# A change to a kernel

A Trainium2 kernel in raw Bass. Each change is traced through the code before it is run; then its result is given, and at the end why.

## The inputs

From the reference program:

~~~python
kernel_name = 'mk_seq_postln_d2_jaxref_r8_d3d2a6'
~~~

The reference program's inputs, by name, type and shape:

~~~text
L0_attn_x: float32 [2, 512, 512]
L0_attn_w_qkv: float32 [512, 768]
L0_attn_w_o: float32 [512, 512]
L0_ffn_bases: int8 [4, 512, 512]
L0_ffn_alphas: float32 [4, 512, 1]
L1_attn_in_proj_w: float32 [18560, 512]
L1_attn_conv_w: float32 [10240, 1, 4]
L1_attn_conv_b: float32 [10240]
L1_attn_dt_bias: float32 [128]
L1_attn_A_log: float32 [128]
L1_attn_D: float32 [128]
L1_attn_norm_w: float32 [8192]
L1_attn_out_w: float32 [512, 8192]
L1_ffn_base_W: float32 [512, 512]
L1_ffn_gate_W: float32 [28, 512]
L1_ffn_lora_A: float32 [28, 8, 512]
L1_ffn_lora_B: float32 [28, 512, 8]
~~~

## The kernel

This version passes the check below. Parts that the changes do not touch are left out, as marked.

~~~python
from contextlib import ExitStack
import numpy as np
import concourse.bass as bass
from concourse import mybir
F32 = mybir.dt.float32
F32R = mybir.dt.float32r
BF16 = mybir.dt.bfloat16
I8 = mybir.dt.int8
U32 = mybir.dt.uint32
ALU = mybir.AluOpType
ACT = mybir.ActivationFunctionType
AX_X = mybir.AxisListType.X
P = 128
SEQS, SEQ, DIM = 2, 512, 512
CHUNKS = SEQS * SEQ // P
CPS = SEQ // P
KT = DIM // P
# ... lines 18 to 24 left out
SSM_HEADS, HEAD_P, STATE, GROUPS, TAPS = 128, 64, 128, 8, 4
INNER = SSM_HEADS * HEAD_P
UNIT_HEADS = SSM_HEADS // GROUPS // 2
# ... lines 28 to 30 left out
STEPS = 2 * CHUNKS
# ... lines 32 to 39 left out
    def sb(self, name, shape, dt=F32, side=None):
        return self.ctx.enter_context(self.nc.sbuf_tensor(name, shape, dt, side=side))
    def ps(self, name, shape, dt=F32):
        return self.ctx.enter_context(self.nc.psum_tensor(name, shape, dt))
    def sem(self, name):
        return self.ctx.enter_context(self.nc.semaphore(name))
def wait(eng, sem, value):
    if not (isinstance(value, int) and value <= 0):
        eng.wait_ge(sem, value)
# ... lines 49 to 52 left out
def over(ap, n):
    p, a = ap.shape
    return ap.unsqueeze(2).to_broadcast([p, a, n])
# ... lines 56 to 64 left out
def attention(nc, d, keep):
    with ExitStack() as ctx:
# ... lines 67 to 116 left out
        k_done, exp_done, pv_done = n.sem("key_scores"), n.sem("exp_done"), n.sem("pv_done")
# ... lines 118 to 154 left out
        with nc.Block() as block:
# ... lines 156 to 170 left out
            def _(pe):
# ... lines 172 to 191 left out
                def flip_q(b, par, j):
                    for c in range(CPS):
                        src = qs[:, par, c, 2 * j:2 * j + 2].rearrange("p h n -> p (h n)")
                        last = pe.transpose(pF[0:ROWS, b, c * P:(c + 1) * P], src.bitcast(F32), ident[:])
                    last.then_inc(f_done, 1)
                def flip_k(b, par):
                    for c in range(CPS):
                        src = ks[:, par, c].rearrange("p u n -> p (u n)")
                        last = pe.transpose(pF[0:ROWS, b, c * P:(c + 1) * P], src.bitcast(F32), ident[:])
                    last.then_inc(f_done, 1)
                def flip_max(b):
                    for c in range(CPS):
                        src = mx[:, c].rearrange("p j n -> p (j n)")[:, 0:68]
# ... lines 205 to 289 left out
            def _(act):
                def empty_projection(c):
                    act.wait_ge(proj_done, c + 1)
                    src = (pF if c < CPS else pKO)[:, 2 * (c % 2):2 * (c % 2) + 2].rearrange("p a n -> p (a n)")
# ... lines 294 to 335 left out
            def _(dve):
# ... lines 337 to 369 left out
                def columns(it):
                    dve.wait_ge(*out_of(it, AHEAD[-1]))
                    at = mx[:, :, :, 0:4].rearrange("p c j (h two) -> p (c j) h two", two=2)
                    src = top[:].rearrange("p c (j h) -> p (c j) h", h=2)
# ... lines 374 to 407 left out
            def _(pool):
# ... lines 409 to 435 left out
                def rotate(it, par):
                    if isinstance(it, int):
                        src = qkv[:, it]
                    else:
                        src = qkv[:, bass.ds(it, 1)].rearrange("p a c n -> p (a c) n")
# ... lines 441 to 483 left out
        self.first = [("x", j, 0) for j in range(UT)] + [("bc", 0, 0), ("bc", 0, 1), ("bc", 1, 0)]
# ... lines 485 to 515 left out
            return sems["cb"], g * CHUNKS + event[1] + 1
# ... lines 517 to 533 left out
class Front:
# ... lines 535 to 545 left out
        self.cumB = n.sb("cum_all", [P, UNIT_HEADS, P])
        self.tab = n.sb("tables_in", [P, 2, 3, CHUNKS, 2 * UNIT_HEADS])
# ... lines 548 to 551 left out
        self.in_staged, self.in_cum, self.in_tables = n.sem("in_staged"), n.sem("in_cum"), n.sem("in_tables")
# ... lines 553 to 569 left out
        first = (g + ahead) * 2 * UNIT_HEADS
# ... lines 571 to 578 left out
    def cums(self, sp, cum_rows, g, k, ahead=0):
# ... lines 580 to 582 left out
    def exps(self, sp, exp_rows, dst, sem, g, k):
# ... lines 584 to 604 left out
    def activate(self, act, event, index, par):
        kind, j, b = event
        act.wait_ge(self.taps, (TAPS - 1) * (index + 1))
        if kind == "x":
            dst, src = tile_of(self.X, b, j), self.conv[:, par].rearrange("p (q t) -> p q t", t=P)
        else:
            dst, src = self.BC[:, j, b * SEQ:(b + 1) * SEQ], self.conv[:, par]
# ... lines 612 to 637 left out
class Ahead:
# ... lines 639 to 658 left out
        self.stats_done, self.var_done, self.rstd_done = n.sem("stats4"), n.sem("var4"), n.sem("rstd4")
# ... lines 660 to 666 left out
        for i, (lo, hi) in enumerate(self.HALVES):
            sp.dma_start(self.lora[0:hi - lo, i], w[lo:hi, :]).then_inc(self.in_b4, 16)
    def high_part(self, act, k):
        act.wait_ge(self.in_w4[k], 16)
        act.activation(self.high[k], self.raw[k], ACT.Copy).then_inc(self.w4_high, 1)
    def low_part(self, pool, k, gate_done):
# ... lines 673 to 675 left out
        pool.tensor_tensor(self.low[k], self.raw[k], self.high[k].bitcast(F32), ALU.subtract).then_inc(self.w4_low, 1)
    def moments(self, dve, i, src):
        dve.bn_stats(self.stats[:, i % 2], src).then_inc(self.stats_done, 1)
        dve.wait_ge(self.stats_done, 2 * i + 1)
        dve.bn_aggr(self.mv[:, i], self.stats[:, i % 2]).then_inc(self.stats_done, 1)
        dve.wait_ge(self.stats_done, 2 * i + 2)
        dve.tensor_scalar(self.mv[:, i, 1:2], self.mv[:, i, 1:2], EPS, None, ALU.add).then_inc(self.var_done, 1)
# ... lines 683 to 685 left out
    def norm(self, dve, i, dst, sem):
        dve.wait_ge(self.rstd_done, i + 1)
        dve.tensor_scalar(dst, dst, self.mv[:, i, 0:1], self.rstd[:, i:i + 1], ALU.subtract, ALU.mult).then_inc(sem, 1)
def layer0_tail(nc, d, keep):
    with ExitStack() as ctx:
# ... lines 691 to 702 left out
        head_small = n.sb("head_small", [P, 4])
# ... lines 704 to 708 left out
            aT = n1.sb("srcT", [P, 2, 2, KT, P], F32R)
        dt = n.sb("dt", [P, SEQS * SEQ])
# ... lines 711 to 718 stand in the diff
        in_dt, in_head = n.sem("in_dt"), n.sem("in_head")
        const2 = n.sem("const2")
        flipped, flip_out, mm_done, sum_done = n.sem("flipped"), n.sem("flip_out"), n.sem("mm_done"), n.sem("sum_done")
        stats_done, var_done, rstd_done, norm_done = n.sem("stats_done"), n.sem("var_done"), n.sem("rstd_done"), n.sem("norm2_done")
        high2, w_dt_high, w_dt_low = n.sem("src_high"), n.sem("w_dt_high_done"), n.sem("w_dt_low_done")
        w_lin_high, w_lin_low = n.sem("w_lin_high"), n.sem("w_lin_low")
        dt_done, soft, scan = n.sem("dt_done"), n.sem("softplus_steps"), n.sem("decay_steps")
# ... lines 726 to 728 left out
        def source(stage, c, k):
            if stage == 0:
                b, cc = divmod(c, CPS)
# ... lines 732 to 734 left out
        with nc.Block() as block:
            @block.sync
            def _(sp):
                sp.dma_start(w_dt[:], d["w_dt"]).then_inc(in_dt, 16)
                sp.dma_start(head_small[:, 0:2], d["head_small"]).then_inc(in_head, 16)
# ... lines 740 to 754 left out
                for i in (0, 1):
                    sp.wait_ge(th_out, (i + 1) * CHUNKS)
                    sp.dma_start(keep["table_dram"][:, i], tables[:, i]).then_inc(to_dram, 16)
                sp.dma_start(keep["last_dram"], tables[P - 1:P, 0]).then_inc(to_dram, 16)
# ... lines 759 to 767 left out
            def _(pe):
                fills = 0
                def flip(stage, c):
# ... lines 771 to 773 left out
                    wait(pe, flip_out, fills - 1)
                    for k in range(KT):
                        last = pe.transpose(pT[:, fills % 2, k * P:(k + 1) * P], source(stage, c, k), ident[:])
                    last.then_inc(flipped, 1)
                    fills += 1
                def product(stage, c):
                    i = stage * CHUNKS + c
                    pe.wait_ge(flip_out, i + 1)
# ... lines 782 to 794 left out
                def channels(lo, hi):
                    for i in range(lo, hi):
                        wait(pe, front.taps, (TAPS - 1) * (i - 1))
                        front.project(pe, PLAN.first[i], i % 2, 0, 0)
                pe.wait_ge(flip_out, 3 * CHUNKS)
# ... lines 800 to 802 left out
                for b in range(SEQS):
                    cols = slice(b * SEQ, (b + 1) * SEQ)
                    split_product(pe, pD[:, b], [lambda k, w=w: w[:, k] for w in (dt_high, dt_low)],
                                  [lambda k, x=x: x[:, k, cols] for x in (x_high, x_low)], KT).then_inc(dt_done, 1)
                channels(2, BEFORE_TABLES)
# ... lines 808 to 817 stand in the diff
            def _(act):
                for i in range(3 * CHUNKS):
                    if 2 <= i < 2 + KT:
                        act.activation(w_parts[1][0][:, i - 2], wq_t[:, i - 2], ACT.Copy).then_inc(w_lin_high, 1)
                    if i == CHUNKS:
                        act.wait_ge(in_dt, 16)
                        act.activation(dt_high[:], w_dt[:], ACT.Copy).then_inc(w_dt_high, 1)
                    act.wait_ge(flipped, i + 1)
                    src = pT[:, i % 2].rearrange("p (k t) -> p k t", k=KT)
# ... lines 827 to 832 left out
                    act.activation(dst, src, ACT.Copy).then_inc(high2, 1)
# ... lines 834 to 845 left out
                act.activation(dt[:], both, ACT.Identity, bias=head_small[:, 0:1]).then_inc(soft, 1)
                act.wait_ge(soft, 1)
                act.activation(dabs[:], dt[:], ACT.Abs).then_inc(soft, 1)
                act.wait_ge(soft, 2)
                act.activation(dabs[:], dabs[:], ACT.Exp, scale=-1.0).then_inc(soft, 1)
# ... lines 851 to 865 stand in the diff
                for i in range(BEFORE_TABLES, len(PLAN.first) + 1):
                    channel(i)
            @block.vector
# ... lines 869 to 875 stand in the diff
                    dve.wait_ge(mm_done, i + 1)
                    wait(dve, norm_done, i - CHUNKS + 1)
                    dve.tensor_tensor(dst[:, c], pM[:, i % 2], res[:, c], ALU.add).then_inc(sum_done, 1)
                    dve.wait_ge(sum_done, i + 1)
                    dve.bn_stats(stats[:, i % 2], dst[:, c]).then_inc(stats_done, 1)
                    dve.wait_ge(stats_done, 2 * i + 1)
                    dve.bn_aggr(mv[:, i], stats[:, i % 2]).then_inc(stats_done, 1)
                    dve.wait_ge(stats_done, 2 * i + 2)
                    dve.tensor_scalar(ve[:, i:i + 1], mv[:, i, 1:2], EPS, None, ALU.add).then_inc(var_done, 1)
                def norm(i):
                    stage, c = divmod(i, CHUNKS)
                    dst = x0 if stage == 0 else acc
                    dve.wait_ge(rstd_done, i + 1)
                    dve.tensor_scalar(dst[:, c], dst[:, c], mv[:, i, 0:1], rstd[:, i:i + 1],
                                      ALU.subtract, ALU.mult).then_inc(norm_done, 1)
                def low_part(i):
# ... lines 892 to 898 left out
                    dve.tensor_tensor(low, pT[:, i % 2].rearrange("p (k t) -> p k t", k=KT), high.bitcast(F32),
                                      ALU.subtract).then_inc(flip_out, 1)
# ... lines 901 to 951 left out
class Experts:
# ... lines 953 to 958 left out
        self.pT, self.pB, self.pS, self.pH = banks
# ... lines 960 to 980 left out
        self.flipped, self.flip_out = n.sem("flipped4"), n.sem("flip_out4")
# ... lines 982 to 1008 left out
        for i, (lo, hi) in enumerate(self.ahead.HALVES):
# ... lines 1010 to 1012 left out
        for i, (lo, hi) in enumerate(self.ahead.HALVES):
# ... lines 1014 to 1041 left out
        for i, (lo, hi) in enumerate(self.ahead.HALVES):
# ... lines 1043 to 1058 left out
    def choose(self, dve, c):
# ... lines 1060 to 1076 left out
        dve.tensor_scalar(self.gates[:, par, 0], self.iota[:], p[:, 0:1], p[:, 5:6], ALU.is_equal, ALU.mult).then_inc(self.pick_steps, 1)
        then(dve.tensor_scalar(self.gates[:, par, 1], self.iota[:], p[:, 1:2], p[:, 6:7], ALU.is_equal, ALU.mult), 9)
        dve.scalar_tensor_tensor(self.gates[:, par, 0], self.gates[:, par, 0], 1.0, self.gates[:, par, 1],
                                 ALU.mult, ALU.add).then_inc(self.gate_sum, 1)
        dve.wait_ge(self.gate_sum, c + 1)
        wait(dve, self.hflip, c - 1)
        dve.scalar_tensor_tensor(self.h[:, par].rearrange("p (e r) -> p e r", r=RANK),
                                 self.side[:, par, EXPERTS:].rearrange("p (e r) -> p e r", r=RANK), LORA_SCALE,
                                 over(self.gates[:, par, 0], RANK), ALU.mult, ALU.mult).then_inc(self.h_done, 1)
    def finish(self, dve, c):
        dve.wait_ge(self.base_done, c + 1)
        dve.tensor_tensor(self.z[:, c], self.pB[:, c % 2], self.x3[:, c], ALU.add).then_inc(self.z_done, 1)
# ... lines 1089 to 1100 left out
def mixer(nc, d, keep, out):
    with ExitStack() as ctx:
# ... lines 1103 to 1105 left out
        X, SG, BC, cumB, tab, skip, p_mix = front.X, front.SG, front.BC, front.cumB, front.tab, front.skip, front.p_mix
# ... lines 1107 to 1109 left out
        cb = n.sb("cb", [P, CHUNKS, P])
        causal = n.sb("causal", [P, P])
        decay = keep["wq_t"][:].rearrange("p k n -> p (k n)").rearrange("p (a h t) -> p a h t", a=2, h=UNIT_HEADS)
# ... lines 1113 to 1119 stand in the diff
        ysq = n.sb("y_squares", [P, UT, P])
        one = n.sb("one_column", [P, 1])
        ssq = n.sb("sum_squares", [P, CHUNKS])
# ... lines 1123 to 1128 left out
        p_gate, p_intra = p_gate_intra[:, 0], p_gate_intra[:, 1]
        p_inter, p_state = p_inter_state[:, 0], p_inter_state[:, 1]
        p_out, p_flip = n.ps("p_out", [P, 512]), n.ps("p_flip", [P, 512])
        in_staged, in_cum, in_tables, in_small = front.in_staged, front.in_cum, front.in_tables, front.in_small
        mix_done, taps, conv_done = front.mix_done, front.taps, front.conv_done
        const3 = n.sem("const3")
# ... lines 1135 to 1146 stand in the diff
        st_done, state_steps, state_done = n.sem("st_done"), n.sem("state_steps"), n.sem("state_done")
        intra_done, y_sum, y_done = n.sem("intra_done"), n.sem("y_sum"), n.sem("y_done")
# ... lines 1149 to 1151 left out
        experts = Experts(nc, n, d, keep, out, (p_inter_state, p_gate_intra, p_mix, p_flip))
# ... lines 1153 to 1161 left out
        def n_feeds(g, k):
            return g * (2 * PER_HALF) + sum(feeds(i % CHUNKS) for i in range(k))
        def n_decays(g, k):
            return g * (2 * SEQS * (CPS - 2)) + sum(feeds(i % CHUNKS) and carries(i % CHUNKS) for i in range(k))
        def step(g, k):
            return g * STEPS + k
# ... lines 1168 to 1174 left out
        with nc.Block() as block:
            @block.sync
            def _(sp):
                def group(g, first, last):
                    for k in range(STEPS):
# ... lines 1180 to 1186 stand in the diff
                            front.exps(sp, keep["exp_rows"], ecum, in_exp, g, k)
                        if first and k == 0:
# ... lines 1189 to 1193 left out
                        if k == 2 and not last:
                            sp.wait_ge(exp_done, step(g, 0) + 1)
                            wait(sp, xskip_done, step(g, 0))
# ... lines 1197 to 1217 left out
                        if last and k == 2 * CHUNKS - 3:
                            sp.wait_ge(out_split, 2 * GROUPS * UT)
                            sp.wait_ge(front.x_w_split, 2 * GROUPS * UT)
# ... lines 1221 to 1227 stand in the diff
            @block.tensor
            def _(pe):
                freed = {"taps": taps, "cb": cb_done}
                def flip_x(g, k):
                    c = k % CHUNKS
                    src = chunk_of(X, c // CPS, c % CPS)
                    wait(pe, flip_out, step(g, k))
                    for j in range(UT):
                        m = pe.transpose(p_flip[:, j * P:(j + 1) * P], src[:, j], ident[:])
                    m.then_inc(flip_done, 1)
                def project_out(g, k):
                    s, half = step(g, k), k // CHUNKS
                    if k % CHUNKS == 0:
                        pe.wait_ge(out_split, (g * 2 + half + 1) * UT)
                    pe.wait_ge(y_split, s + 1)
                    wait(pe, out_free, s)
                    split_product(pe, p_out[:], [lambda j, i=i: yT[:, i, j] for i in range(2)],
                                  [lambda j, i=i: wo[:, i, j] for i in range(2)], UT).then_inc(out_done, 1)
                def square_sums(g, k, dst):
                    s = step(g, k)
# ... lines 1248 to 1254 left out
                def project_gate(s):
                    phase, j = gate_tile(s)
                    unit, b = divmod(phase, SEQS)
# ... lines 1258 to 1263 left out
                def group(g, first, last):
                    for k in range(STEPS):
# ... lines 1266 to 1269 left out
                        before = None if first and k == 0 else (g if k else g - 1, (k - 1) % STEPS)
# ... lines 1271 to 1281 left out
                        if c == 0:
                            if before:
                                project_gate(s)
                                project_out(*before)
# ... lines 1286 to 1297 left out
                        else:
# ... lines 1299 to 1302 left out
                            if carries(c):
                                pe.wait_ge(state_done, n_feeds(g, k))
                                wait(pe, xskip_done, s)
# ... lines 1306 to 1308 left out
                                                  state[:, 2 * j:2 * j + 2].rearrange("p h e -> p (h e)"),
                                                  BC[:, 1, cols], start=True, stop=True)
# ... lines 1311 to 1318 stand in the diff
                                pe.wait_ge(cb_done, g * CHUNKS + c + 1)
                            wait(pe, state_done, n_feeds(g, k))
                            pe.matmul(p_state[:], Btok[:, c], xs[:].rearrange("p h e -> p (h e)"),
                                      start=True, stop=True).then_inc(st_done, 1)
# ... lines 1323 to 1337 stand in the diff
                groups(pe, group)
                pe.wait_ge(ms_read, GROUPS * STEPS - 1)
                experts.flip(pe, 0)
                pe.wait_ge(state_done, n_feeds(GROUPS, 0))
                experts.flip(pe, 1)
                project_out(GROUPS - 1, STEPS - 1)
                pe.wait_ge(flip_out, GROUPS * STEPS)
                square_sums(GROUPS - 1, STEPS - 1, p_flip)
# ... lines 1346 to 1350 left out
            def _(act):
                def gate_high_part(unit, j):
# ... lines 1353 to 1355 left out
                    act.activation(wg[:, 0, j].rearrange("p k n -> p (k n)"), staged[:, j], ACT.Copy).then_inc(gate_high, 1)
                def out_high_part(unit, half):
                    act.wait_ge(in_staged, unit * 32 + 32)
                    for j in range(UT):
                        at_ = UT * (TAPS + 1) + j
                        act.activation(wo[:, 0, j], staged[:, j], ACT.Copy, scale=small[:, half, at_:at_ + 1]).then_inc(out_high, 1)
                for j in range(UT):
# ... lines 1363 to 1371 stand in the diff
                    wait(act, out_done, s)
                    act.activation(yT[:, 0].rearrange("p j t -> p (j t)"), p_intra, ACT.Copy).then_inc(y_high, 1)
                def square_y(g, k):
                    act.wait_ge(y_split, step(g, k) + 1)
                    wait(act, ms_mm, step(g, k))
                    act.activation(ysq[:].rearrange("p j t -> p (j t)"), p_intra, ACT.Square).then_inc(sq_done, 1)
                def keep_half(g, k):
                    act.wait_ge(out_done, step(g, k) + 1)
                    wait(act, acc_done, (g - 1) * CHUNKS + k + 1)
                    act.activation(half_out[:, k % CHUNKS], p_out[:], ACT.Copy).then_inc(out_free, 1)
                def scale_out(g, c):
                    act.wait_ge(out_free, step(g, CHUNKS + c) + 1)
                    act.wait_ge(rms_done, g * CHUNKS + c + 1)
                    act.activation(half_out[:, c], half_out[:, c], ACT.Copy, scale=rms[:, c:c + 1]).then_inc(out_scaled, 1)
# ... lines 1386 to 1403 stand in the diff
                    phase, j = gate_tile(s)
                    act.wait_ge(gate_done, s + AHEAD + 1)
# ... lines 1406 to 1408 left out
                def channels_of(e, index, par, g, k):
                    if e[0] == "x":
                        act.wait_ge(xskip_done, step(g, k) + 1)
# ... lines 1412 to 1414 left out
                def group(g, first, last):
                    for k in range(STEPS):
                        half, c = divmod(k, CHUNKS)
                        s = step(g, k)
                        before = None if first and k == 0 else (g if k else g - 1, (k - 1) % STEPS)
                        target = 1 - half if c >= CPS else half
                        convs = [(i, e) for i, e in enumerate(PLAN.events(g, k, last)) if e[0][0] != "cb"]
# ... lines 1422 to 1427 left out
                        if c == 0:
                            if before:
                                late = [e for e in PLAN.events(*before, False) if e[0][0] != "cb"]
                                for e, _, index in late:
                                    channels_of(e, index, PLAN.conv_parity(before[1], e), *before)
                                square_y(*before)
# ... lines 1434 to 1466 left out
                        if c == CHUNKS - 1:
# ... lines 1468 to 1476 left out
                            if not half:
                                keep_half(*before)
# ... lines 1479 to 1485 left out
                        if before[1] < CHUNKS:
                            keep_half(*before)
# ... lines 1488 to 1503 left out
            def _(dve):
                dve.memset(neg_half[:], -0.5).then_inc(const3, 1)
                dve.memset(one[:], 1.0).then_inc(const3, 1)
                def out_low_part(unit, half):
                    for j in range(UT):
                        at_ = UT * (TAPS + 1) + j
# ... lines 1510 to 1534 stand in the diff
                    dve.tensor_tensor(yT[:, 1].rearrange("p j t -> p (j t)"), p_intra,
                                      yT[:, 0].rearrange("p j t -> p (j t)").bitcast(F32), ALU.subtract).then_inc(y_split, 1)
                def mean_square(g, k, src=p_inter):
                    half, c = divmod(k, CHUNKS)
                    dve.wait_ge(ms_mm, step(g, k) + 1)
                    if half == 0:
                        dve.tensor_copy(ssq[:, c:c + 1], src[:, 0:1]).then_inc(ms_read, 1)
                        return
                    dve.tensor_scalar(mean_sq[:, c, 0:1], src[:, 0:1], ssq[:, c:c + 1], 1.0 / GROUP_W,
                                      ALU.add, ALU.mult).then_inc(ms_read, 1)
                    dve.wait_ge(ms_read, step(g, k) + 1)
                    dve.tensor_scalar(mean_sq[:, c, 1:2], mean_sq[:, c, 0:1], EPS, None, ALU.add).then_inc(ms_done, 1)
                def out_halves(g, k):
                    c = k % CHUNKS
                    dve.wait_ge(out_done, step(g, k) + 1)
                    dve.tensor_tensor(half_out[:, c], p_out[:], half_out[:, c], ALU.add).then_inc(out_free, 1)
                def out_sum(g, c):
                    dve.wait_ge(out_free, step(g, CHUNKS + c) + 1)
# ... lines 1553 to 1555 left out
                    dve.scalar_tensor_tensor(acc[:, c], half_out[:, c], rms[:, c:c + 1], acc[:, c],
                                             ALU.mult, ALU.add).then_inc(acc_done, 1)
                def skip_part(g, k):
                    half, c = divmod(k, CHUNKS)
                    src = chunk_of(X, c // CPS, c % CPS)
                    for j in range(UT):
                        gain = skip[:, g % 2, half, j:j + 1]
                        if carries(c):
                            m = dve.scalar_tensor_tensor(xskip[:, j], src[:, j], gain, p_inter[:, j * P:(j + 1) * P],
                                                         ALU.mult, ALU.add)
                        else:
                            m = dve.tensor_scalar(xskip[:, j], src[:, j], gain, None, ALU.mult)
                    m.then_inc(xskip_done, 1)
                def make_y(g, k):
                    s, c = step(g, k), k % CHUNKS
                    dve.wait_ge(intra_done, s + 1)
                    dve.wait_ge(xskip_done, s + 1)
                    dve.tensor_tensor(p_intra[:], p_intra[:], xskip[:].rearrange("p j t -> p (j t)"),
                                      ALU.add).then_inc(y_sum, 1)
                    dve.wait_ge(sg_done, (s // CPS + 1) * CPS)
                    dve.wait_ge(y_sum, s + 1)
                    tiles = p_intra.rearrange("p (j t) -> p j t", t=P)
                    dve.tensor_tensor(tiles, tiles, chunk_of(SG, c // CPS, c % CPS), ALU.mult).then_inc(y_done, 1)
# ... lines 1579 to 1584 left out
                def group(g, first, last):
                    for k in range(STEPS):
                        half, c = divmod(k, CHUNKS)
                        s = step(g, k)
                        mine = slice(half * UNIT_HEADS, (half + 1) * UNIT_HEADS)
                        events = PLAN.events(g, k, last)
                        before = None if first and k == 0 else (g if k else g - 1, (k - 1) % STEPS)
                        older = None if first and k < 2 else (g if k > 1 else g - 1, (k - 2) % STEPS)
                        if c == 0 and before:
                            y_low_part(*before)
                        if older:
# ... lines 1596 to 1610 stand in the diff
                            nc_ = n_carries(g, k)
                            dve.wait_ge(inter_done, nc_ + 1)
                            dve.wait_ge(in_exp, (nc_ + 1) * 32)
                            dve.tensor_tensor(p_inter[:], p_inter[:], ecum[:].rearrange("p j t -> p (j t)"),
                                              ALU.mult).then_inc(carried_done, 1)
                            dve.wait_ge(carried_done, nc_ + 1)
                            skip_part(g, k)
                            if feeds(c):
                                if k == 1:
                                    dve.wait_ge(exps_done, g + 1)
                                dve.tensor_tensor(state[:], state[:], over(exps[:, 1, c, mine], HEAD_P),
                                                  ALU.mult).then_inc(state_steps, 1)
# ... lines 1623 to 1633 stand in the diff
                            for i, (e, fill, index) in enumerate(events):
                                if e[0] != "cb":
# ... lines 1636 to 1650 left out
                        if feeds(c):
                            nf = n_feeds(g, k)
                            flat = state[:].rearrange("p h e -> p (h e)")
                            dve.wait_ge(st_done, nf + 1)
                            if carries(c):
                                dve.wait_ge(state_steps, n_decays(g, k) + 1)
                                dve.tensor_tensor(flat, p_state[:], flat, ALU.add).then_inc(state_done, 1)
# ... lines 1658 to 1669 left out
                mean_square(GROUPS - 1, STEPS - 1, p_flip)
# ... lines 1671 to 1680 left out
            def _(pool):
# ... lines 1682 to 1685 left out
                def gate_low_part(unit, j):
                    pool.wait_ge(gate_high, unit * UT + j + 1)
# ... lines 1688 to 1693 stand in the diff
                    c = k % CHUNKS
                    pool.wait_ge(ms_done, g * CHUNKS + c + 1)
                    pool.tensor_tensor(rms[:, c:c + 1], mean_sq[:, c, 1:2], neg_half[:], ALU.pow).then_inc(rms_done, 1)
                def add_out(g, c):
                    at_ = g * CHUNKS + c
                    pool.wait_ge(out_scaled, at_ + 1)
                    pool.tensor_tensor(acc[:, c], acc[:, c], half_out[:, c], ALU.add).then_inc(acc_done, 1)
                def sum_squares(s):
                    pool.wait_ge(sq_done, s + 1)
                    pool.tensor_tensor(ysq[:, 0:2], ysq[:, 0:2], ysq[:, 2:4], ALU.add).then_inc(sq_sum, 1)
                    pool.wait_ge(sq_sum, s * 2 + 1)
                    pool.tensor_tensor(ysq[:, 0], ysq[:, 0], ysq[:, 1], ALU.add).then_inc(sq_sum, 1)
                def group(g, first, last):
                    for k in range(STEPS):
                        half, c = divmod(k, CHUNKS)
# ... lines 1709 to 1737 stand in the diff
                            add_out(g, c - 3)
                        if k in (1, 2, 3) and not first:
                            add_out(g - 1, CHUNKS - 4 + k)
# ... lines 1741 to 1752 left out
                inverse_rms(GROUPS - 1, STEPS - 2)
                sum_squares(GROUPS * STEPS - 1)
                inverse_rms(GROUPS - 1, STEPS - 1)
# ... lines 1756 to 1760 left out
def build(nc, d, out):
    cum_rows = nc.dram_tensor("cum_rows", [GROUPS, 2, CHUNKS, UNIT_HEADS * P], F32, kind="Internal").ap()
    exp_rows = nc.dram_tensor("exp_rows", [GROUPS, 2, CHUNKS, UNIT_HEADS * P], F32, kind="Internal").ap()
# ... lines 1764 to 1840 left out
~~~

## The check

Each version is built for the chip and then run in the instruction-level simulator with its race detector on. The run must end, and the outputs must be finite and agree with the reference within bounds. A version can fail by a data race, a semaphore race, a deadlock, NaN or inf, wrong values, a read of memory that it has not written, or a refusal by the build. The simulator fills memory that was never written with NaN and refuses most reads of bytes that still belong to an earlier tile.

## Change 1, to the kernel above

~~~diff
--- before.py
+++ after.py
@@ -711,8 +711,7 @@
         dabs = n.sb("dt_abs", [P, SEQS * SEQ])
         cum = n.sb("cum", [P, SEQS * SEQ])
         tables = n.sb("tables", [P, 2, CHUNKS, SSM_HEADS])
-        cumT, log_dtT = tables[:, 0], tables[:, 1]
-        log_dt = dt
+        cumT, dtT = tables[:, 0], tables[:, 1]
         pT = n.ps("pT2", [P, 2, 512])
         pM = n.ps("pM2", [P, 2, 512])
         pD = n.ps("pD2", [P, 2, 512])
@@ -808,10 +807,8 @@
                 pe.wait_ge(scan, CHUNKS + 1)
                 for i in range(2 * CHUNKS):
                     c = i % CHUNKS
-                    if i == CHUNKS:
-                        pe.wait_ge(soft, 6)
                     wait(pe, th_out, i - 1)
-                    src = (cum if i < CHUNKS else log_dt)[:, c * P:(c + 1) * P]
+                    src = (cum if i < CHUNKS else dt)[:, c * P:(c + 1) * P]
                     pe.transpose(pT[:, i % 2, 0:P], src, ident[:]).then_inc(th_done, 1)
                 channels(BEFORE_TABLES, len(PLAN.first))
             @block.scalar
@@ -851,15 +848,12 @@
                 act.wait_ge(soft, 3)
                 act.activation(head_small[:, 2:3], head_small[:, 1:2], ACT.Exp).then_inc(soft, 1)
                 act.activation(dabs[:], dabs[:], ACT.Ln, bias=1.0).then_inc(soft, 1)
-                act.wait_ge(const2, 3)
-                act.wait_ge(stats_done, 4 * CHUNKS + 1)
-                act.activation(log_dt[:], dt[:], ACT.Ln, bias=head_small[:, 3:4]).then_inc(soft, 1)
                 front.activate(act, PLAN.first[0], 0, 0)
                 for i in range(2, BEFORE_TABLES):
                     channel(i)
                 for i in range(2 * CHUNKS):
                     act.wait_ge(th_done, i + 1)
-                    act.activation((cumT if i < CHUNKS else log_dtT)[:, i % CHUNKS], pT[:, i % 2, 0:P],
+                    act.activation((cumT if i < CHUNKS else dtT)[:, i % CHUNKS], pT[:, i % 2, 0:P],
                                    ACT.Copy).then_inc(th_out, 1)
                 act.wait_ge(scan, CHUNKS + 1)
                 act.activation(dabs[:], cum[:], ACT.Exp).then_inc(exp_rows_done, 1)
@@ -869,7 +863,6 @@
             def _(dve):
                 dve.memset(neg_half[:], -0.5).then_inc(const2, 1)
                 dve.memset(ones[:], 1.0).then_inc(const2, 1)
-                dve.memset(head_small[:, 3:4], 1e-30).then_inc(const2, 1)
                 def residual(i):
                     stage, c = divmod(i, CHUNKS)
                     dst, res = x0 if stage == 0 else acc, x0
@@ -1113,7 +1106,10 @@
         logs = n.sb("end_logs", [P, CHUNKS, 2 * UNIT_HEADS])
         exps = n.sb("group_exps", [P, 2, CHUNKS, 2 * UNIT_HEADS])
         state = n.sb("state", [P, UNIT_HEADS, HEAD_P])
-        xtok = n.sb("x_tokens", [P, 2, UNIT_HEADS, HEAD_P])
+        neg = n.sb("minus_cum", [P, 2, CHUNKS, 2 * UNIT_HEADS])
+        dtend = n.sb("group_dt_end", [P, CHUNKS, 2 * UNIT_HEADS])
+        xtok = n.sb("x_tokens", [P, UNIT_HEADS, HEAD_P])
+        xdt = n.sb("x_dt", [P, UNIT_HEADS, HEAD_P])
         xs = n.sb("x_to_state", [P, UNIT_HEADS, HEAD_P])
         xskip = n.sb("x_skip", [P, UT, P])
         ecum = n.sb("exp_cum", [P, UT, P])
@@ -1135,12 +1131,12 @@
         gate_high, gate_split = n.sem("gate_high"), n.sem("gate_split")
         out_high, out_split = n.sem("out_high"), n.sem("out_split")
         y_high = n.sem("y_high")
-        logs_done, exps_done = n.sem("end_logs_done"), n.sem("exps_done")
-        arg_done, exp_done, decay_done = n.sem("arg_done"), n.sem("decay_exp_done"), n.sem("decay_done")
+        logs_done, exps_done, dtend_done = n.sem("end_logs_done"), n.sem("exps_done"), n.sem("dt_end_done")
+        exp_done, decay_done = n.sem("decay_exp_done"), n.sem("decay_done")
         flip_done, flip_out = n.sem("flip_done"), n.sem("flip_emptied")
         in_exp, y_split = n.sem("in_exp"), n.sem("y_split")
         sq_sum, ms_mm, ms_read = n.sem("squares_summed"), n.sem("ms_product"), n.sem("ms_read")
-        xs_done, xskip_done = n.sem("xs_done"), n.sem("xskip_done")
+        xs_done, xdt_done, xskip_done = n.sem("xs_done"), n.sem("xdt_done"), n.sem("xskip_done")
         gate_done, sg_done = n.sem("gate_done"), n.sem("sg_done")
         cb_done = n.sem("cb_done")
         inter_done, carried_done = n.sem("inter_done"), n.sem("carried_done")
@@ -1180,7 +1176,7 @@
                         half, c = divmod(k, CHUNKS)
                         s = step(g, k)
                         if k + 1 < STEPS or not last:
-                            sp.wait_ge(arg_done, s + 1)
+                            sp.wait_ge(exp_done, s + 1)
                             front.cums(sp, keep["cum_rows"], g, (k + 1) % STEPS, (k + 1) // STEPS)
                         if carries(c):
                             wait(sp, carried_done, n_carries(g, k))
@@ -1221,7 +1217,7 @@
                             sp.wait_ge(conv_done, PLAN.ready(g, CHUNKS + CPS - 1, ("x", UT - 1, 1)))
                             ahead.load_weights(sp, d["w_experts"])
                         if last and k == 2 * CHUNKS - 1:
-                            sp.wait_ge(arg_done, GROUPS * STEPS)
+                            sp.wait_ge(exp_done, GROUPS * STEPS)
                             ahead.load_lora(sp, d["w_lora_b"])
                 groups(sp, group)
                 experts.sync(sp)
@@ -1311,8 +1307,7 @@
                                 m.then_inc(inter_done, 1)
                             for i, e in convs:
                                 conv_event(i, e)
-                            if c < CHUNKS - 1:
-                                project_out(*before)
+                            project_out(*before)
                         if feeds(c):
                             pe.wait_ge(xs_done, n_feeds(g, k) + 1)
                             if half == 0:
@@ -1323,15 +1318,13 @@
                         if (k + 1) % CPS:
                             flip_x(g, k + 1)
                         pe.wait_ge(decay_done, s + 1)
-                        pe.wait_ge(flip_out, s + 1)
+                        pe.wait_ge(xdt_done, s + 1)
                         wait(pe, sq_done, s)
                         for h in range(UNIT_HEADS):
                             j, a = divmod(h, 2)
-                            m = pe.matmul(p_intra[a * HEAD_P:(a + 1) * HEAD_P, j * P:(j + 1) * P], xtok[:, k % 2, h],
+                            m = pe.matmul(p_intra[a * HEAD_P:(a + 1) * HEAD_P, j * P:(j + 1) * P], xdt[:, h],
                                           decay[:, k % 2, h], start=True, stop=True)
                         m.then_inc(intra_done, 1)
-                        if c == CHUNKS - 1:
-                            project_out(*before)
                         if before:
                             wait(pe, xskip_done, s + 1)
                             square_sums(*before, p_inter)
@@ -1363,9 +1356,8 @@
                     gate_high_part(0, j)
                 def empty_x(g, k):
                     act.wait_ge(flip_done, step(g, k) + 1)
-                    wait(act, intra_done, step(g, k) - 1)
-                    wait(act, xs_done, n_feeds(g, k - 1) if k else n_feeds(g - 1, STEPS - 1))
-                    act.activation(xtok[:, k % 2].rearrange("p h e -> p (h e)"), p_flip[:], ACT.Copy).then_inc(flip_out, 1)
+                    wait(act, xdt_done, step(g, k))
+                    act.activation(xtok[:].rearrange("p h e -> p (h e)"), p_flip[:], ACT.Copy).then_inc(flip_out, 1)
                 def high_y(g, k):
                     s = step(g, k)
                     act.wait_ge(y_done, s + 1)
@@ -1386,18 +1378,20 @@
                 def group_exps(g):
                     act.wait_ge(logs_done, 2 * g + 2)
                     wait(act, state_steps, n_decays(g, 0))
-                    wait(act, xs_done, n_feeds(g, 0))
+                    wait(act, dtend_done, g)
                     act.activation(exps[:, 0].rearrange("p c h -> p (c h)"),
                                    logs[:].rearrange("p c h -> p (c h)"), ACT.Exp)
                     act.activation(exps[:, 1].rearrange("p c h -> p (c h)"),
                                    tab[:, g % 2, 2].rearrange("p c h -> p (c h)"), ACT.Exp).then_inc(exps_done, 1)
                 def decay_exps(s, k, lo=0, hi=UNIT_HEADS):
                     half, c = divmod(k, CHUNKS)
-                    act.wait_ge(arg_done, s + 1)
+                    if lo == 0:
+                        act.wait_ge(in_cum, s * 16 + 16)
+                        wait(act, intra_done, s - 1)
                     for h in range(lo, hi):
                         head = half * UNIT_HEADS + h
-                        m = act.activation(decay[:, k % 2, h], decay[:, k % 2, h], ACT.Exp,
-                                           bias=tab[:, s // STEPS % 2, 1, c, head:head + 1])
+                        m = act.activation(decay[:, k % 2, h], cumB[:, h], ACT.Exp,
+                                           bias=neg[:, s // STEPS % 2, c, head:head + 1])
                     if hi == UNIT_HEADS:
                         m.then_inc(exp_done, 1)
                 def silu_gate(s):
@@ -1510,25 +1504,13 @@
                         dve.wait_ge(out_high, unit * UT + j + 1)
                         dve.scalar_tensor_tensor(wo[:, 1, j], staged[:, j], small[:, half, at_:at_ + 1],
                                                  wo[:, 0, j].bitcast(F32), ALU.mult, ALU.subtract).then_inc(out_split, 1)
-                def end_logs(g):
-                    dve.wait_ge(in_tables, g * 80 + 80)
-                    wait(dve, exps_done, g)
-                    dve.tensor_tensor(logs[:], tab[:, g % 2, 2], tab[:, g % 2, 0], ALU.subtract).then_inc(logs_done, 1)
-                    dve.wait_ge(logs_done, 2 * g + 1)
-                    dve.tensor_tensor(logs[:], logs[:], tab[:, g % 2, 1], ALU.add).then_inc(logs_done, 1)
-                def arguments(s, k):
-                    half, c = divmod(k, CHUNKS)
-                    dve.wait_ge(in_cum, s * 16 + 16)
-                    if k == 0:
-                        dve.wait_ge(in_tables, s // STEPS * 80 + 80)
-                    wait(dve, intra_done, s - 1)
-                    for h in range(UNIT_HEADS):
-                        head = half * UNIT_HEADS + h
-                        own = tab[:, s // STEPS % 2, 0, c, head:head + 1]
-                        m = dve.tensor_scalar(decay[:, k % 2, h], cumB[:, h], own, own, ALU.min, ALU.subtract)
-                    m.then_inc(arg_done, 1)
-                end_logs(0)
-                arguments(0, 0)
+                def decayed(g, k):
+                    c = k % CHUNKS
+                    dve.wait_ge(exp_done, step(g, k) + 1)
+                    dve.wait_ge(cb_done, g * CHUNKS + (c + 1 if k < CHUNKS else CHUNKS))
+                    dve.scalar_tensor_tensor(decay[:, k % 2], decay[:, k % 2], 1.0,
+                                             cb[:, c].unsqueeze(1).to_broadcast([P, UNIT_HEADS, P]),
+                                             ALU.min, ALU.mult).then_inc(decay_done, 1)
                 dve.wait_ge(const3, 4)
                 def y_low_part(g, k):
                     dve.wait_ge(y_high, step(g, k) + 1)
@@ -1596,15 +1578,11 @@
                             mean_square(*older)
                         if older and older[1] >= CHUNKS:
                             out_halves(*older)
-                        if c > 1 and not (last and k == STEPS - 1):
-                            arguments(s + 1, (k + 1) % STEPS)
                         if half == 0:
                             bank = PLAN.parity(k, 0)
                             dve.wait_ge(mix_done, events[0][1] + 1)
                             dve.tensor_copy(Btok[:, c], p_mix[:, bank, 0:P])
                             dve.tensor_tensor(cb[:, c], p_mix[:, bank, P:2 * P], causal[:], ALU.mult).then_inc(cb_done, 1)
-                        if c < 2:
-                            arguments(s + 1, k + 1)
                         if c and before:
                             y_low_part(*before)
                         if carries(c):
@@ -1623,11 +1601,12 @@
                         else:
                             dve.wait_ge(conv_done, len(PLAN.first) if first and k == 0 else
                                         PLAN.ready(g, k - 1, ("x", UT - 1, c // CPS)))
+                            if not s:
+                                dve.wait_ge(in_tables, 80)
                             skip_part(g, k)
                         if last and half and c > 1:
                             out_sum(g, c - 2)
-                        if k == STEPS - 1 and not last:
-                            end_logs(g + 1)
+                        decayed(g, k)
                         if half and c in (1, 2) and not last:
                             front.bc_high_part(dve, g * 5 + 6, c - 1)
                         def taps_of(events):
@@ -1688,6 +1667,16 @@
                     pool.tensor_tensor(wg[:, 1, j].rearrange("p k n -> p (k n)"), staged[:, j],
                                        wg[:, 0, j].rearrange("p k n -> p (k n)").bitcast(F32),
                                        ALU.subtract).then_inc(gate_split, 1)
+                def end_logs(g):
+                    pool.wait_ge(in_tables, g * 80 + 80)
+                    wait(pool, exps_done, g)
+                    pool.tensor_tensor(logs[:], tab[:, g % 2, 2], tab[:, g % 2, 0], ALU.subtract).then_inc(logs_done, 1)
+                    pool.tensor_scalar(neg[:, g % 2], tab[:, g % 2, 0], -1.0, None, ALU.mult).then_inc(logs_done, 1)
+                def dt_end(g):
+                    pool.wait_ge(exps_done, g + 1)
+                    pool.tensor_tensor(dtend[:], tab[:, g % 2, 1], exps[:, 0], ALU.mult).then_inc(dtend_done, 1)
+                    pool.wait_ge(dtend_done, g + 1)
+                end_logs(0)
                 for j in range(UT):
                     gate_low_part(0, j)
                 def inverse_rms(g, k):
@@ -1709,29 +1698,25 @@
                         s = step(g, k)
                         mine = slice(half * UNIT_HEADS, (half + 1) * UNIT_HEADS)
                         before = (g if k else g - 1, (k - 1) % STEPS)
-                        if k == 0:
-                            pool.wait_ge(exps_done, g + 1)
                         older = (g if k > 1 else g - 1, (k - 2) % STEPS)
                         def to_state():
                             wait(pool, st_done, n_feeds(g, k))
-                            pool.tensor_tensor(xs[:], xtok[:, k % 2], over(exps[:, 0, c, mine], HEAD_P),
+                            pool.tensor_tensor(xs[:], xtok[:], over(dtend[:, c, mine], HEAD_P),
                                                ALU.mult).then_inc(xs_done, 1)
-                        def decayed():
-                            if not (first and k < 2) and older[1] >= CHUNKS:
-                                inverse_rms(*older)
-                            pool.wait_ge(exp_done, s + 1)
-                            if half == 0:
-                                pool.wait_ge(cb_done, g * CHUNKS + c + 1)
-                            pool.tensor_tensor(decay[:, k % 2], decay[:, k % 2],
-                                               cb[:, c].unsqueeze(1).to_broadcast([P, UNIT_HEADS, P]),
-                                               ALU.mult).then_inc(decay_done, 1)
-                        if c % CPS == 0:
-                            decayed()
+                        def to_scores():
+                            wait(pool, intra_done, s)
+                            pool.tensor_tensor(xdt[:], xtok[:], over(tab[:, g % 2, 1, c, mine], HEAD_P),
+                                               ALU.mult).then_inc(xdt_done, 1)
+                        if k == 0:
+                            dt_end(g)
+                        pool.wait_ge(flip_out, s + 1)
                         if feeds(c):
-                            pool.wait_ge(flip_out, s + 1)
                             to_state()
-                        if c % CPS:
-                            decayed()
+                        to_scores()
+                        if not (first and k < 2) and older[1] >= CHUNKS:
+                            inverse_rms(*older)
+                        if k == STEPS - 2 and not last:
+                            end_logs(g + 1)
                         if not (first and k == 0):
                             sum_squares(s - 1)
                         if half and c > 2 and not last:
~~~

### Trace

**Step 1. The hunks, in order.**
- `tables`: second half renamed `dtT`; the alias `log_dt` is gone.
- PE tail: `soft` 6 wait removed; `dt` is transposed instead of `log_dt`.
- ACT tail: the `Ln` into `log_dt` and two waits (`const2` 3, `stats_done`) removed. DVE: memset of `head_small[:, 3:4]` removed.
- Mixer buffers: `neg`, `dtend`, `xdt` added; `xtok` single.
- Semaphores: `arg_done` out; `dtend_done`, `xdt_done` in.
- SP: two `arg_done` waits become `exp_done`.
- PE: `project_out(*before)` always before the intra product; that product reads `xdt`.
- ACT: `empty_x`, `group_exps`, `decay_exps` get new waits, `empty_x` and `decay_exps` also new operands.
- DVE: `end_logs`, `arguments` out; `decayed` in; an `in_tables` wait at step 0.
- Pool: `end_logs`, `dt_end`, `to_scores` in; `decayed` out; new order.

**Step 2. First kernel part: is `dt` final when PE transposes it?** PE executes `pe.wait_ge(scan, CHUNKS + 1)` ahead of both halves of the loop. The old `Ln` read `dt` as the finished step size, and the scan consumes it. The DVE lines that finish `dt` and raise `scan` are left out. The overwrite of `dt` by `Ln` has gone, so no later writer is printed. The removed increment was `soft`'s sixth; its only printed waiter went with it. The third `const2` increment and its printed waiter went together, and so did column 3 of `head_small`. Waits on either in left-out lines cannot be seen.

`dabs[:]` is rewritten by `ACT.Exp` after `act.wait_ge(scan, CHUNKS + 1)`, which still stands, so the lost `stats_done` wait leaves that write covered.

**Step 3. Space and operands.** UNIT_HEADS = 128/8/2 = 8. Per partition `neg` takes 2·8·16·4 = 1024 B, `dtend` 512 B, `xdt` 2048 B, and `xtok` drops 2048 B: net +1536 B. The total cannot be formed. One semaphore more net. Pool operands are all SBUF. The DVE `scalar_tensor_tensor` has two SBUF inputs, both starting at partition 0, so the Vector page's hang condition about different quadrants does not arise. `xdt` is F32 like the old `xtok`.

**Step 4. `logs`, `neg`, `exps`, `dtend`.** Pool `end_logs(0)`: waits `in_tables` 80, then raises `logs_done` to 1 and 2. The two writes touch different buffers, so no wait is needed between them. ACT `group_exps(0)` waits 2. `dt_end(0)` waits `exps_done` 1, writes `dtend`, raises `dtend_done` to 1 and waits for it before `to_state`.

Middle trip: `end_logs(1)` at k = 14 of group 0 waits `in_tables` 160 and `exps_done` 1, so `logs` has been read. `group_exps(1)` waits `logs_done` 4, `dtend_done` 1 (dt_end(0) has read `exps[:, 0]`) and the state decays (DVE has read `exps[:, 1]`). No self-wait: the tables for group 1 are requested by SP at k = 2, long before Pool's k = 14. The last group skips `end_logs` by `not last`.

**Step 5. Is `neg` written before `decay_exps` reads it?** `decay_exps` itself waits `in_cum` and `intra_done`, not `logs_done`. The order must come from `group_exps(g)` preceding it on ACT, or from another wait. For g ≥ 1, Pool issues `to_scores` of k = 15 after `end_logs(g)`, and intra of k = 15 needs `xdt_done`. For s = 0 the call order on ACT is in lines left out. This one stays unresolved by the print.

**Step 6. `tab` reuse.** Pool now reads `tab[:, g % 2, 1]` in `to_scores` up to the group's last step. Does SP overwrite it early? At k = 2 of group 1 (s = 18), SP has first executed `sp.wait_ge(exp_done, s + 1)`, which is 19. Exponential 18 waits `intra_done` 17, which is intra of steps 0..16, and intra 16 needs `xdt_done` 17. Thus `to_scores` of step 15 has ended before the new tables for group 2 arrive in group 0's half.

**Step 7. `skip` for later groups.** DVE waits `in_tables` only `if not s`. At s = 16 it reads `skip[:, 1]`. Before that, `make_y` of step 15 waits `intra_done` 16, which needs `xdt_done` 16, which Pool raises after its own `in_tables` 160 wait at k = 14. That chain orders the load before the read.

**Step 8. `cumB` and `decay`.** `cumB` has one slot: SP reloads for s+1 after `exp_done` s+1, raised by the last head's exponential, the sole remaining reader. `decay[:, k % 2]` at s: ACT waits `intra_done` s−1, so step s−2's product has read the slot, and that product had waited `decay_done`. With `lo` > 0 the wait is skipped, but that part follows the first part on the same queue. DVE `decayed` waits `exp_done` s+1; PE waits `decay_done` s+1. `cb[:, c]` is written and read on DVE with a `cb_done` wait between; the next group's write follows the second-half read through DVE's `intra_done` wait in `make_y`, since PE waits `decay_done` before that product.

**Step 9. `xtok`, `xdt`, `xs`.** s = 0: ACT fills `xtok`, `flip_out` 1; Pool reads it for `to_state`, then `to_scores`, `xdt_done` 1. s = 1: ACT waits `xdt_done` 1. The GPSIMD page says each core starts the next instruction after finishing its share, so all cores done with `to_scores` means `to_state` has been read through too. `xdt` is rewritten at s after `intra_done` s. `xs` is still guarded by `st_done`.

**Step 10. Do the waits form a ring?** Pool s needs `intra_done` s, which is PE step s−1, which needs `xdt_done` s (Pool s−1), `decay_done` s (DVE s−1) and `sq_done` s−1. All point backwards. `inverse_rms(older)` and `sum_squares(s - 1)` come after `to_scores`; PE squares `before` after intra s, which needs this same `to_scores`, already issued ahead of them.

The moved `project_out` at c = 7 waits `y_split` s, `out_free` s, and at c = 7 no `out_split`. DVE raises `y_split` in `y_low_part(*before)` ahead of `decayed`. Steps c = 1..6 already had that order; ACT's special lines for c = 7 are left out.

A new stall remains: DVE now blocks on `exp_done` in mid-step, ahead of its tap events. Should ACT place the end of `decay_exps(s)` behind a channel event fed by those taps, the two would hang. That ACT order is in left-out lines.

**Step 11. Values.** Old: exp(min(cum_t, cum_s) − cum_s + log dt). New: min(exp(cum_t − cum_s), 1)·cb, with dt moved into `xdt` and `dtend`. These agree for t ≥ s. For t < s the exponential may grow large or become inf; `ALU.min` with 1.0 precedes `ALU.mult`, so the masked zero of `cb` meets 1, not inf, and no NaN arises from finite `cum`. Whether inf is reached depends on inputs not shown; it would be confined to `decay` until clamped. `dtend` = dt·exp(end − cum) matches the old `exps[:, 0]`.

**Step 12. Weighing.** No certain fault was met. The main risks are the unclamped exponential, ACT's unseen order against DVE's `exp_done` wait, and the unseen order of `group_exps(0)` before the first `neg` read. The riskiest new access is Pool's late read of `tab[:, g % 2, 1]`, closed by `sp.wait_ge(exp_done, s + 1)` at k = 2. The forecast is a pass.

Verdict before the run: it passes the check (chance of passing: 68 in 100).

### Result

The version produced NaN or inf.

~~~text
NonfiniteError: dt.float32@cum_all_set:[[1024, 128], [1, 128]]_acted has 1869 nonfinite elements, 11.407470703125%
~~~

## Trying a fix

Step 11 named this overflow, and its clamp comes too late: the message's `cum_all_set` is `cumB`, input of the `ACT.Exp` in `decay_exps`, and 1869 of that head's 128×128 outputs are nonfinite. The repair must bound the argument before `Exp`; `Relu` on ACT does so, keeping DVE's argument pass removed.

~~~diff
--- before.py
+++ after.py
@@ -1107,5 +1107,4 @@
         exps = n.sb("group_exps", [P, 2, CHUNKS, 2 * UNIT_HEADS])
         state = n.sb("state", [P, UNIT_HEADS, HEAD_P])
-        neg = n.sb("minus_cum", [P, 2, CHUNKS, 2 * UNIT_HEADS])
         dtend = n.sb("group_dt_end", [P, CHUNKS, 2 * UNIT_HEADS])
         xtok = n.sb("x_tokens", [P, UNIT_HEADS, HEAD_P])
@@ -1133,5 +1132,5 @@
         y_high = n.sem("y_high")
         logs_done, exps_done, dtend_done = n.sem("end_logs_done"), n.sem("exps_done"), n.sem("dt_end_done")
-        exp_done, decay_done = n.sem("decay_exp_done"), n.sem("decay_done")
+        arg_done, exp_done, decay_done = n.sem("arg_done"), n.sem("decay_exp_done"), n.sem("decay_done")
         flip_done, flip_out = n.sem("flip_done"), n.sem("flip_emptied")
         in_exp, y_split = n.sem("in_exp"), n.sem("y_split")
@@ -1377,5 +1376,5 @@
                     act.activation(half_out[:, c], half_out[:, c], ACT.Copy, scale=rms[:, c:c + 1]).then_inc(out_scaled, 1)
                 def group_exps(g):
-                    act.wait_ge(logs_done, 2 * g + 2)
+                    act.wait_ge(logs_done, g + 1)
                     wait(act, state_steps, n_decays(g, 0))
                     wait(act, dtend_done, g)
@@ -1388,9 +1387,13 @@
                     if lo == 0:
                         act.wait_ge(in_cum, s * 16 + 16)
+                        if k == 0:
+                            act.wait_ge(in_tables, s // STEPS * 80 + 80)
                         wait(act, intra_done, s - 1)
                     for h in range(lo, hi):
                         head = half * UNIT_HEADS + h
-                        m = act.activation(decay[:, k % 2, h], cumB[:, h], ACT.Exp,
-                                           bias=neg[:, s // STEPS % 2, c, head:head + 1])
+                        act.activation(decay[:, k % 2, h], cumB[:, h], ACT.Relu, scale=-1.0,
+                                       bias=tab[:, s // STEPS % 2, 0, c, head:head + 1]).then_inc(arg_done, 1)
+                    act.wait_ge(arg_done, s * UNIT_HEADS + hi)
+                    m = act.activation(decay[:, k % 2, lo:hi], decay[:, k % 2, lo:hi], ACT.Exp, scale=-1.0)
                     if hi == UNIT_HEADS:
                         m.then_inc(exp_done, 1)
@@ -1672,5 +1675,4 @@
                     wait(pool, exps_done, g)
                     pool.tensor_tensor(logs[:], tab[:, g % 2, 2], tab[:, g % 2, 0], ALU.subtract).then_inc(logs_done, 1)
-                    pool.tensor_scalar(neg[:, g % 2], tab[:, g % 2, 0], -1.0, None, ALU.mult).then_inc(logs_done, 1)
                 def dt_end(g):
                     pool.wait_ge(exps_done, g + 1)
~~~

`Relu(cum_s - cum_t)` is never negative, so `Exp` with scale -1 stays near or below 1 and matches the old minimum. One `arg_done` increment per head gives a count of `s * UNIT_HEADS + hi`, provided the left-out calls cover the heads in order. The `in_tables` wait precedes the next table request through `exp_done`. One semaphore is added and 1024 B are freed. The unseen ACT order against DVE's `exp_done` wait remains the main risk. Chance of passing: 77 in 100.

The patched version passed the check.

The pass bears out `Relu` ahead of `Exp` as a cure; the patched version was not run on a chip. It leaves DVE's argument pass out, but gives up the one-pass exponential: ACT makes one `Relu` a head and waits before each `Exp`. `ALU.min` with 1.0 is left nearly idle. Neither dropping `neg` nor the `in_tables` wait was tested alone, and the `arg_done` count guesses at left-out calls.

## Why change 1 failed

The rule comes from the message: an activation result is checked for nonfinite values where it is made, before any later clamp.

In the masked half, t < s, a falling `cum` makes the argument positive, and with large gaps fp32 overflows. An unwritten `neg` is unlikely: the message names nonfinite results of the activation, not a read of memory that was not written. Which head overflowed is not printed. Before the change, `ALU.min, ALU.subtract` in `arguments` kept the exponential's argument from rising with those gaps.

On a chip the failing code would likely give right values, not run: `ALU.min` with 1.0 precedes `ALU.mult`, so inf becomes 1 and meets the zero of `cb`.

The trace in hindsight. Step 11 went wrong. It saw that "the exponential may grow large or become inf", then closed on "`ALU.min` with 1.0 precedes `ALU.mult`". It assumed that only the product matters, although the check lists NaN or inf as a failure apart from wrong values. Step 1 listed the removal of `arguments` and step 12 named the unclamped exponential among the main risks, yet the forecast stayed a pass.

Step 5 also draws a false order for g ≥ 1 from two facts that hold. At s = 16 the exponential waits `intra_done` 15, the products of steps 0 to 14, which need `xdt_done` 15. Pool raises that in step 14's `to_scores()`, before `end_logs(g + 1)` in the same step, so the chain named does not order `neg`. The order, if present, rests on `group_exps` waiting `logs_done`, whose call place is not printed. The patched version has no `neg`: its bias is read from `tab`, behind ACT's own `in_tables` wait at k = 0.

Step 10 miscounts one wait: inside `project_out(*before)` the name `s` is the step of `before`, so the moved call waits `out_free` s−1, not s. The weaker wait leaves the step's finding on order as it was.

To carry over. When a change moves a min from before an exponential to after it, bound the exponential's own argument over the masked elements too; a later clamp does not help where the check looks at each activation result.
